# A change to a kernel

A Trainium2 kernel in raw Bass. Each change is traced through the code before it is run; then its result is given, and at the end why.

## The inputs

From the reference program:

~~~python
kernel_name = 'mk_dlrm_tower_d1_rec_r8_7f5029'
~~~

The reference program's inputs, by name, type and shape:

~~~text
dense_ctx: float32 [512, 16]
ids: int32 [512, 39]
tbl_0: float32 [125000, 32]
tbl_1: float32 [1000, 32]
tbl_2: float32 [1250, 32]
tbl_3: float32 [1000, 32]
tbl_4: float32 [1250, 32]
tbl_5: float32 [1250, 32]
tbl_6: float32 [12500, 32]
tbl_7: float32 [1250, 32]
tbl_8: float32 [1250, 32]
tbl_9: float32 [125000, 32]
tbl_10: float32 [1250, 32]
tbl_11: float32 [12500, 32]
tbl_12: float32 [1250, 32]
tbl_13: float32 [12500, 32]
tbl_14: float32 [12500, 32]
tbl_15: float32 [125000, 32]
tbl_16: float32 [1250, 32]
tbl_17: float32 [1000, 32]
tbl_18: float32 [125000, 32]
tbl_19: float32 [125000, 32]
tbl_20: float32 [1250, 32]
tbl_21: float32 [1250, 32]
tbl_22: float32 [12500, 32]
tbl_23: float32 [1250, 32]
tbl_24: float32 [1000, 32]
tbl_25: float32 [12500, 32]
tbl_26: float32 [1000, 32]
tbl_27: float32 [12500, 32]
tbl_28: float32 [1000, 32]
tbl_29: float32 [125000, 32]
tbl_30: float32 [1000, 32]
tbl_31: float32 [12500, 32]
tbl_32: float32 [1250, 32]
tbl_33: float32 [1250, 32]
tbl_34: float32 [1000, 32]
tbl_35: float32 [1250, 32]
tbl_36: float32 [12500, 32]
tbl_37: float32 [12500, 32]
tbl_38: float32 [1000, 32]
W_top1: float32 [757, 512]
b_top1: float32 [512]
W_top2: float32 [512, 256]
b_top2: float32 [256]
W_top3: float32 [256, 1]
L0_rec_w: float32 [32, 741, 32]
~~~

## The kernel

This version passes the check below.

~~~python
import concourse.bass as bass
from concourse import mybir
from contextlib import ExitStack
F = 39
D = 32
B = 512
P = 128
BT = B // P
Q = P // D
NBLK = (F + Q - 1) // Q
ROWS = [125000, 1000, 1250, 1000, 1250, 1250, 12500, 1250, 1250, 125000, 1250, 12500, 1250, 12500, 12500, 125000, 1250,
        1000, 125000, 125000, 1250, 1250, 12500, 1250, 1000, 12500, 1000, 12500, 1000, 125000, 1000, 12500, 1250, 1250,
        1000, 1250, 12500, 12500, 1000]
KH = 125
ORDER = sorted(range(F), key=lambda f: ROWS[f])[:Q]
ORDER += [f for f in range(F) if f not in ORDER]
J = max(ROWS[f] for f in ORDER[:Q]) // KH
NPAIR = F * (F - 1) // 2
DENSE = 16
H1, H2 = 512, 256
def pair_index(i, j):
    return i * F - i * (i + 1) // 2 + (j - i - 1)
def plan():
    chunks = []
    for f in range(F):
        n = f // Q
        cross = [(m, [(f, tuple(range(Q)))]) for m in range(n)]
        for m in range(0, n - 1, 2):
            chunks.append((f, cross[m:m + 2]))
        if n % 2:
            if f % 2:
                chunks.append((f, [(n - 1, [(f - 1, tuple(range(Q)))]), cross[n - 1]]))
            elif f == F - 1:
                chunks.append((f, [cross[n - 1], (n, [(Q * n + 1, (0,)), (Q * n + 2, (1,)), (Q * n, (2,))])]))
        if f % Q == Q - 1:
            a = Q * n
            chunks.append((f, [(n, [(a + 1, (0, 2, 3))]), (n, [(a + 2, (0,)), (a, (3,)), (a + 3, (2,))])]))
    return chunks
CHUNKS = plan()
TILES = [t for _, tiles in CHUNKS for t in tiles]
PARTS = [(m, f, qs) for m, parts in TILES for f, qs in parts]
NT, NW = len(TILES), len(PARTS)
FIRST_TILE = [sum(len(t) for _, t in CHUNKS[:k]) for k in range(len(CHUNKS) + 1)]
FIRST_PART = [sum(len(p) for _, t in CHUNKS[:k] for _, p in t) for k in range(len(CHUNKS) + 1)]
PIECE = 15
NPIECE = (NW + PIECE - 1) // PIECE
WC = PIECE * P // Q
ROWS_T = P // Q
KT = (NT + ROWS_T - 1) // ROWS_T
NBATCH = (NT + Q - 1) // Q
TBUF, WRING, EHL, NAT = 3, 3, 3, 3
PRODS = 5
NFIRST = 21
FLUSH = (2, 4, 5)
def z_row(t, q):
    return t // ROWS_T, D * (t % Q) + Q * ((t % ROWS_T) // Q) + q
def batch_of(t):
    return t // Q
def last_chunk_of(batch):
    last = min(Q * batch + Q, NT) - 1
    return next(k for k in range(len(CHUNKS)) if FIRST_TILE[k + 1] > last)
def steps():
    out = [("table",), ("onehot", 0), ("table low",), ("onehot", 1)]
    for j in range(J):
        if j + 2 < J:
            out.append(("onehot", j + 2))
        out.append(("slice", j))
        if j == 0:
            out.append(("consts",))
    out += [("weights", 0), ("picked",), ("weights", 1), ("hot low",)]
    piece = 2
    layer1 = [(done, (use, m)) for use, done in enumerate(FLUSH) for m in range(H1 // P)]
    next_layer1 = 0
    first_use = [next((k for k, c in enumerate(CHUNKS) if any(g == f for _, p in c[1] for g, _ in p)), len(CHUNKS))
                 for f in range(F)]
    need = [min(first_use[f:]) for f in range(F)]
    split, stack = Q, 0
    def stacked():
        nonlocal stack
        out.append(("feature", stack))
        stack += 1
        if stack > Q and (stack % Q == 0 or stack == F):
            out.append(("block", (stack - 1) // Q))
    for k in range(len(CHUNKS)):
        while split < F and need[split] <= k + AHEAD_SPLIT:
            if split - stack >= EHL - 1:
                stacked()
            else:
                out.append(("split", split))
                split += 1
        while stack < F and need[stack] <= k + AHEAD_STACK:
            stacked()
        if piece < NPIECE and k % W_CHUNKS == 0:
            out.append(("weights", piece))
            piece += 1
        out.append(("chunk", k))
        if layer1 and k >= max(last_chunk_of(layer1[0][0] * ROWS_T // Q - 1) + 5, next_layer1):
            out.append(("layer1", *layer1.pop(0)[1]))
            next_layer1 = k + LAYER1_GAP
    for _, unit in layer1:
        out.append(("layer1", *unit))
    return out
LAYER1_GAP = 3
TOP_AT = 30
W_CHUNKS = 2
WBUF = 2
AHEAD_SPLIT = 5
AHEAD_STACK = 3
STEPS = steps()
SPARE = [s for s in STEPS if s[0] in ("feature", "block", "layer1")]
USE = {s: n for n, s in enumerate(SPARE)}
EARLY = sum(s in USE for s in STEPS[:STEPS.index(("chunk", 0))])
def bank_of(n):
    return 0 if n >= EARLY else n % (1 + 2 * TBUF)
def use_before(n):
    return max((m for m in range(n) if bank_of(m) == bank_of(n)), default=None)
def tower(nc, dense_t, ids_t, tables, hot_ids, hot_rows, pick_c, w_dense, w1_z, w1_dense, b1_t, w2_t, b2_t, w3_t, ident_c, select_c, out):
    fp32 = mybir.dt.float32
    fp32r = mybir.dt.float32r
    bf16 = mybir.dt.bfloat16
    fp16 = mybir.dt.float16
    int32 = mybir.dt.int32
    ALU = mybir.AluOpType
    ACT = mybir.ActivationFunctionType
    w_split = nc.dram_tensor("w_split", (NPIECE, 2, P, WC), fp32, kind="Internal").ap()
    ctx = ExitStack()
    with ctx:
        def sb(name, shape, dt=fp32):
            return ctx.enter_context(nc.sbuf_tensor(name, shape, dt))
        def sem(name):
            return ctx.enter_context(nc.semaphore(name))
        ids = sb("ids_sb", [P, (F - Q) * BT], mybir.dt.int32)
        e_nat = sb("e_nat", [P, NAT, BT, Q, D])
        e_parts = sb("e_parts", [P, EHL, BT, 2, 2, D], fp32r)
        e_stack_first = sb("e_stack_first", [P, NFIRST, B], fp32r)
        e_blk = sb("e_blk", [P, NBLK, B])
        w_raw = sb("w_raw", [P, WBUF, WC])
        w_parts = sb("w_parts", [P, WBUF, 2, WC], fp32r)
        w_ring = sb("w_ring", [P, WRING, PIECE, P], fp32r)
        prod = sb("prod", [P, PRODS, 2, B])
        z = sb("z", [P, KT, B])
        w1 = sb("w1", [P, KT, H1])
        w1d = sb("w1d", [DENSE, H1])
        dense = sb("dense", [DENSE, B])
        w2 = sb("w2", [P, H1 // P, H2])
        w3 = sb("w3", [P, H2 // P])
        b1 = sb("b1", [P, H1 // P])
        b2 = sb("b2", [P, H2 // P])
        h1 = sb("h1", [P, H1 // P, B])
        h2 = prod[:, 0]
        y = prod[0:1, 1, 0, :]
        ident = sb("ident", [P, P])
        select = sb("select", [P, 2 * D - Q])
        ident_r = sb("ident_r", [P, P], fp32r)
        with ExitStack() as early:
            def early_sb(name, shape, dt):
                return early.enter_context(nc.sbuf_tensor(name, shape, dt))
            table = early_sb("table", [KH, Q, J, D], fp32)
            table_parts = early_sb("table_parts", [KH, 3, Q, J, D], bf16)
            hot_ids_16 = early_sb("hot_ids_16", [KH, Q * B], fp16)
            row_of = early_sb("row_of", [KH, J], fp32)
            pick_in = early_sb("pick_in", [P, 2, P], fp32)
            pick = early_sb("pick", [P, 2, P], fp32r)
            e_high_t = early_sb("e_high_t", [P, B], fp32r)
            e_low_t = early_sb("e_low_t", [P, B], fp32r)
        e_stack_late = sb("e_stack_late", [P, F - NFIRST, B], fp32r)
        hot_ids_in = h1[0:KH].rearrange("p a b -> p (a b)").bitcast(int32)
        onehot = z[0:KH].rearrange("p a b -> p (a b)").bitcast(bf16).rearrange("p (a b) -> p a b", a=KT // 2)
        def e_stack(f):
            return e_stack_first[:, f, :] if f < NFIRST else e_stack_late[:, f - NFIRST, :]
        t_ps = [ctx.enter_context(nc.psum_tensor(f"t_ps{i}", [P, 2, B], fp32)) for i in range(TBUF)]
        z_ps = ctx.enter_context(nc.psum_tensor("z_ps", [P, B], fp32))
        spare = ctx.enter_context(nc.psum_tensor("spare", [P, B], fp32))
        h1_ps = [t_ps[m // 2][:, m % 2, :] for m in range(H1 // P)]
        h2_ps = [t_ps[2][:, m, :] for m in range(H2 // P)]
        y_ps = z_ps[0:1, :]
        ids_in = sem("ids_in")
        row_of_in = sem("row_of_in")
        consts_in = sem("consts_in")
        top_in = sem("top_in")
        table_in = sem("table_in")
        hot_ids_arrived = sem("hot_ids_arrived")
        pick_ready = sem("pick_ready")
        table_high = sem("table_high")
        table_rest = sem("table_rest")
        table_mid = sem("table_mid")
        table_low = sem("table_low")
        hot_ids_ready = sem("hot_ids_ready")
        onehot_ready = sem("onehot_ready")
        onehot_used = sem("onehot_used")
        picked_out = sem("picked_out")
        hot_high = sem("hot_high")
        hot_low = sem("hot_low")
        gathered = [sem(f"gathered{f}") for f in range(F)]
        pad_zeroed = sem("pad_zeroed")
        e_high = sem("e_high")
        e_low = sem("e_low")
        spare_filled = sem("spare_filled")
        spare_out = sem("spare_out")
        w_raw_in = [sem(f"w_raw_in{i}") for i in range(WBUF)]
        w_high = sem("w_high")
        w_low = sem("w_low")
        w_saved = [sem(f"w_saved{i}") for i in range(WBUF)]
        w_loaded = [sem(f"w_loaded{i}") for i in range(WRING)]
        t_ready = sem("t_ready")
        prod_ready = sem("prod_ready")
        summed = sem("summed")
        z_out = sem("z_out")
        h1_sum = sem("h1_sum")
        h1_added = sem("h1_added")
        h1_ready = sem("h1_ready")
        h2_sum = sem("h2_sum")
        h2_ready = sem("h2_ready")
        y_sum = sem("y_sum")
        y_ready = sem("y_ready")
        y_stored = sem("y_stored")
        def bank(step):
            at = bank_of(USE[step]) - 1
            return spare[:] if at < 0 else t_ps[at // 2][:, at % 2, :]
        def rows_twice(f):
            rows = e_nat[:, f // Q % NAT, :, f % Q, :]
            return bass.AP(rows.tensor, rows.offset, [rows.ap[0], rows.ap[1], [0, 2], rows.ap[2]])
        block = ctx.enter_context(nc.Block())
        @block.gpsimd
        def _(pool):
            nc.gpsimd.memset(e_blk[P - D:P, NBLK - 1, :], 0.0).then_inc(pad_zeroed, 1)
            pool.wait_ge(ids_in, 16)
            def gather(f):
                if f % Q == 0 and f // Q > NAT:
                    pool.wait_ge(spare_filled, USE["block", f // Q - NAT] + 1)
                for bt in range(BT):
                    at = (f - Q) * BT + bt
                    pool.indirect_dma_start(
                        out=e_nat[:, f // Q % NAT, bt, f % Q, :], out_offset=None, in_=tables[ORDER[f]],
                        in_offset=bass.IndirectOffsetOnAxis(ap=ids[:, at:at + 1], axis=0),
                    ).then_inc(gathered[f], 16)
            for f in range(Q, F):
                gather(f)
        @block.sync
        def _(sp):
            def raw(i):
                sp.dma_start(w_raw[:, i % WBUF, :], w_dense[i]).then_inc(w_raw_in[i % WBUF], 16)
            def load(i):
                sp.wait_ge(w_saved[i % WBUF], 16 * (i // WBUF + 1))
                if i >= WRING:
                    last = PIECE * (i - WRING + 1)
                    sp.wait_ge(t_ready, next(k for k in range(len(CHUNKS)) if FIRST_PART[k + 1] >= last) + 1)
                for s in range(2):
                    piece = w_split[i, s]
                    twice = bass.AP(piece.tensor, piece.offset, [[0, 2], [Q * WC, D], [1, Q * WC]])
                    sp.dma_start(w_ring[2 * D * s:2 * D * (s + 1), i % WRING].bitcast(fp32).rearrange("p a b -> p (a b)"),
                                 twice).then_inc(w_loaded[i % WRING], 16)
            sp.dma_start(ids[:], ids_t).then_inc(ids_in, 16)
            for q in range(Q):
                sp.dma_start(table[:, q], tables[ORDER[q]].rearrange("(p j) x -> p j x", p=KH)).then_inc(table_in, 16)
            every = bass.AP(hot_ids.tensor, hot_ids.offset, [[0, KH], [1, Q * B]])
            sp.dma_start(hot_ids_in, every).then_inc(hot_ids_arrived, 16)
            sp.dma_start(row_of[:], hot_rows).then_inc(row_of_in, 16)
            sp.dma_start(pick_in[:], pick_c).then_inc(consts_in, 16)
            sp.dma_start(ident[:], ident_c).then_inc(consts_in, 16)
            sp.dma_start(select[:], select_c).then_inc(consts_in, 16)
            raw(0)
            raw(1)
            loaded = 0
            for step in STEPS:
                if step[0] == "weights":
                    i = step[1]
                    sp.wait_ge(w_high, i + 1)
                    sp.wait_ge(w_low, i + 1)
                    sp.dma_start(w_split[i].rearrange("s p x -> p s x"),
                                 w_parts[:, i % WBUF].bitcast(fp32)).then_inc(w_saved[i % WBUF], 16)
                    if i + WBUF < NPIECE:
                        raw(i + WBUF)
                    if loaded < min(i, WRING):
                        load(loaded)
                        loaded += 1
                elif step[0] == "chunk":
                    if WRING <= loaded < NPIECE and FIRST_PART[step[1]] >= PIECE * (loaded - WRING + 1):
                        load(loaded)
                        loaded += 1
                    if step[1] == TOP_AT:
                        sp.wait_ge(hot_ids_ready, 1)
                        for tile, source in ((w1, w1_z), (w1d, w1_dense), (dense, dense_t), (w2, w2_t), (w3, w3_t),
                                             (b1, b1_t), (b2, b2_t)):
                            sp.dma_start(tile[:], source).then_inc(top_in, 16)
            sp.wait_ge(y_ready, 1)
            sp.dma_start(out.rearrange("b o -> o b"), y).then_inc(y_stored, 16)
            sp.wait_ge(y_stored, 16)
        @block.scalar
        def _(act):
            z_taken = 0
            top_waited = False
            def take_z():
                nonlocal z_taken
                last = min(ROWS_T // Q * (z_taken + 1), NBATCH)
                act.wait_ge(summed, last)
                nc.scalar.copy(z[:, z_taken, :], z_ps[:]).then_inc(z_out, 1)
                z_taken += 1
            for step in STEPS:
                if step[0] == "weights":
                    i = step[1]
                    act.wait_ge(w_raw_in[i % WBUF], 16 * (i // WBUF + 1))
                    if i >= WBUF:
                        act.wait_ge(w_saved[i % WBUF], 16 * (i // WBUF))
                    nc.scalar.copy(w_parts[:, i % WBUF, 0, :], w_raw[:, i % WBUF, :]).then_inc(w_high, 1)
                elif step[0] == "split":
                    f = step[1]
                    act.wait_ge(gathered[f], 16 * BT)
                    if f - Q >= EHL:
                        act.wait_ge(spare_filled, USE["feature", f - EHL] + 1)
                    nc.scalar.copy(e_parts[:, f % EHL, :, :, 0, :], rows_twice(f)).then_inc(e_high, 1)
                elif step[0] == "feature":
                    f = step[1]
                    act.wait_ge(spare_filled, USE[step] + 1)
                    nc.scalar.copy(e_stack(f), bank(step)).then_inc(spare_out, 1)
                elif step[0] == "table":
                    act.wait_ge(table_in, 16 * Q)
                    nc.scalar.copy(table_parts[:, 0], table[:]).then_inc(table_high, 1)
                    act.wait_ge(table_rest, 1)
                    nc.scalar.copy(table_parts[:, 1], table[:]).then_inc(table_mid, 1)
                elif step[0] == "picked":
                    act.wait_ge(onehot_used, J)
                    nc.scalar.copy(e_blk[:, 0, :], z_ps[:]).then_inc(picked_out, 1)
                    nc.scalar.copy(e_high_t[:], z_ps[:]).then_inc(hot_high, 1)
                elif step[0] == "block":
                    n = step[1]
                    rows = min(F - Q * n, Q) * D
                    act.wait_ge(spare_filled, USE[step] + 1)
                    nc.scalar.copy(e_blk[0:rows, n, :], bank(step)[0:rows, :]).then_inc(spare_out, 1)
                elif step[0] == "layer1" and step[1] == 0:
                    m = step[2]
                    if not top_waited:
                        act.wait_ge(top_in, 16 * 7)
                        top_waited = True
                    act.wait_ge(spare_filled, USE[step] + 1)
                    nc.scalar.activation(h1[:, m, :], spare[:], ACT.Identity, bias=b1[:, m:m + 1]).then_inc(spare_out, 1)
                elif step[0] == "chunk":
                    if z_taken < KT - 1 and step[1] >= last_chunk_of(ROWS_T // Q * (z_taken + 1) - 1) + 3:
                        take_z()
            while z_taken < KT:
                take_z()
            for m in range(H1 // P):
                act.wait_ge(h1_added, m + 1)
                nc.scalar.activation(h1[:, m, :], h1[:, m, :], ACT.Relu).then_inc(h1_ready, 1)
            for m in range(H2 // P):
                act.wait_ge(h2_sum, m + 1)
                nc.scalar.activation(h2[:, m, :], h2_ps[m], ACT.Relu, bias=b2[:, m:m + 1]).then_inc(h2_ready, 1)
            act.wait_ge(y_sum, 1)
            nc.scalar.copy(y, y_ps).then_inc(y_ready, 1)
        @block.vector
        def _(dve):
            dve.wait_ge(pad_zeroed, 1)
            seen = set()
            for step in STEPS:
                if step[0] == "table":
                    dve.wait_ge(table_high, 1)
                    nc.vector.tensor_tensor(table[:], table[:], table_parts[:, 0], ALU.subtract).then_inc(table_rest, 1)
                    dve.wait_ge(hot_ids_arrived, 16)
                    nc.vector.tensor_copy(hot_ids_16[:], hot_ids_in).then_inc(hot_ids_ready, 1)
                    dve.wait_ge(row_of_in, 16)
                elif step[0] == "onehot":
                    j = step[1]
                    dve.wait_ge(hot_ids_ready, 1)
                    if j >= KT // 2:
                        dve.wait_ge(onehot_used, j - KT // 2 + 1)
                    nc.vector.tensor_scalar(onehot[:, j % (KT // 2), :], hot_ids_16[:], row_of[:, j:j + 1], None,
                                            ALU.is_equal).then_inc(onehot_ready, 1)
                elif step[0] == "table low":
                    dve.wait_ge(table_mid, 1)
                    nc.vector.tensor_tensor(table_parts[:, 2], table[:], table_parts[:, 1],
                                            ALU.subtract).then_inc(table_low, 1)
                elif step[0] == "consts":
                    dve.wait_ge(consts_in, 16 * 3)
                    nc.vector.tensor_copy(ident_r[:], ident[:])
                    nc.vector.tensor_copy(pick[:], pick_in[:]).then_inc(pick_ready, 1)
                elif step[0] == "hot low":
                    dve.wait_ge(hot_high, 1)
                    nc.vector.tensor_tensor(e_low_t[:], e_blk[:, 0, :], e_high_t[:].bitcast(fp32),
                                            ALU.subtract).then_inc(hot_low, 1)
                elif step[0] == "weights":
                    i = step[1]
                    dve.wait_ge(w_high, i + 1)
                    nc.vector.tensor_tensor(w_parts[:, i % WBUF, 1, :], w_raw[:, i % WBUF, :],
                                            w_parts[:, i % WBUF, 0, :].bitcast(fp32), ALU.subtract).then_inc(w_low, 1)
                elif step[0] == "split":
                    f = step[1]
                    dve.wait_ge(e_high, f - Q + 1)
                    nc.vector.tensor_tensor(e_parts[:, f % EHL, :, :, 1, :], rows_twice(f),
                                            e_parts[:, f % EHL, :, :, 0, :].bitcast(fp32), ALU.subtract).then_inc(e_low, 1)
                elif step[0] == "chunk":
                    k = step[1]
                    tiles = CHUNKS[k][1]
                    first, n = tiles[0][0], len(tiles)
                    by = e_blk[:, first:first + 2, :]
                    if tiles[-1][0] == first:
                        by = e_blk[:, first:first + 1, :].to_broadcast([P, n, B])
                    dve.wait_ge(t_ready, k + 1)
                    for m in sorted({m for m, _ in tiles} - seen):
                        if m == 0:
                            dve.wait_ge(picked_out, 1)
                        else:
                            dve.wait_ge(spare_out, USE["block", m] + 1)
                        seen.add(m)
                    if k >= PRODS:
                        dve.wait_ge(summed, batch_of(FIRST_TILE[k - PRODS + 1] - 1) + 1)
                    nc.vector.tensor_tensor(prod[:, k % PRODS, 0:n, :], t_ps[k % TBUF][:, 0:n, :], by,
                                            ALU.mult).then_inc(prod_ready, 1)
                elif step[0] == "layer1" and step[1] > 0:
                    m = step[2]
                    dve.wait_ge(spare_filled, USE[step] + 1)
                    nc.vector.tensor_tensor(h1[:, m, :], spare[:], h1[:, m, :], ALU.add).then_inc(spare_out, 1)
            for m in range(H1 // P):
                dve.wait_ge(h1_sum, m + 1)
                nc.vector.tensor_tensor(h1[:, m, :], h1_ps[m], h1[:, m, :], ALU.add).then_inc(h1_added, 1)
        @block.tensor
        def _(pe):
            batches = 0
            def sums(upto):
                nonlocal batches
                while batches < NBATCH and last_chunk_of(batches) < upto:
                    b = batches
                    pe.wait_ge(prod_ready, last_chunk_of(b) + 1)
                    per = ROWS_T // Q
                    if b == 0:
                        pe.wait_ge(hot_high, 1)
                    elif b % per == 0:
                        pe.wait_ge(z_out, b // per)
                    for t in range(Q * b, min(Q * b + Q, NT)):
                        k = next(k for k in range(len(CHUNKS)) if FIRST_TILE[k + 1] > t)
                        g, at = t % Q, Q * (b % per)
                        last = nc.tensor.matmul(z_ps[D * g:D * (g + 1), :], select[:, D - Q - at:2 * D - Q - at],
                                                prod[:, k % PRODS, t - FIRST_TILE[k], :],
                                                start=(b % per == 0), stop=(b % per == per - 1 or t + Q >= NT))
                    last.then_inc(summed, 1)
                    batches += 1
            def spare_free(step):
                if use_before(USE[step]) is not None:
                    pe.wait_ge(spare_out, use_before(USE[step]) + 1)
            stacks = 0
            top_waited = False
            for step in STEPS:
                if step[0] == "slice":
                    j = step[1]
                    if j == 0:
                        pe.wait_ge(table_low, 1)
                    pe.wait_ge(onehot_ready, j + 1)
                    for i in range(3):
                        for q in range(Q):
                            last = nc.tensor.matmul(z_ps[D * q:D * (q + 1), :], table_parts[:, i, q, j, :],
                                                    onehot[:, j % (KT // 2), q * B:(q + 1) * B],
                                                    start=(j == 0 and i == 0), stop=(j == J - 1 and i == 2))
                    last.then_inc(onehot_used, 1)
                elif step[0] == "feature" and step[1] < Q:
                    f = step[1]
                    if f == 0:
                        pe.wait_ge(pick_ready, 1)
                        pe.wait_ge(hot_low, 1)
                    spare_free(step)
                    rows = slice(D * (f % Q), D * (f % Q + 1))
                    nc.tensor.matmul(bank(step), pick[rows, 0, :], e_high_t[rows, :], start=True, stop=False)
                    nc.tensor.matmul(bank(step), pick[rows, 1, :], e_low_t[rows, :], start=False,
                                     stop=True).then_inc(spare_filled, 1)
                elif step[0] == "feature":
                    f = step[1]
                    pe.wait_ge(e_low, f - Q + 1)
                    spare_free(step)
                    for bt in range(BT):
                        parts = e_parts[:, f % EHL, bt].rearrange("p r s x -> p (r s x)")
                        last = nc.tensor.matmul(bank(step)[:, bt * P:(bt + 1) * P], parts, ident_r[:], start=True, stop=True)
                    last.then_inc(spare_filled, 1)
                elif step[0] == "block":
                    n = step[1]
                    fs = min(F - Q * n, Q)
                    spare_free(step)
                    for bt in range(BT):
                        last = nc.tensor.transpose(bank(step)[0:fs * D, bt * P:(bt + 1) * P],
                                                   e_nat[:, n % NAT, bt, 0:fs, :].rearrange("p f x -> p (f x)"), ident[:])
                    last.then_inc(spare_filled, 1)
                elif step[0] == "layer1":
                    use, m = step[1:]
                    cols = slice(m * P, (m + 1) * P)
                    if not top_waited:
                        pe.wait_ge(top_in, 16 * 7)
                        top_waited = True
                    spare_free(step)
                    pe.wait_ge(z_out, FLUSH[use])
                    kts = range(FLUSH[use - 1] if use else 0, FLUSH[use])
                    if use == 0:
                        nc.tensor.matmul(spare[:], w1d[:, cols], dense[:], start=True, stop=False)
                    for kt in kts:
                        last = nc.tensor.matmul(spare[:], w1[:, kt, cols], z[:, kt, :],
                                                start=(use > 0 and kt == kts[0]), stop=(kt == kts[-1]))
                    last.then_inc(spare_filled, 1)
                elif step[0] == "chunk":
                    k = step[1]
                    sums(k - TBUF + 1)
                    if k >= TBUF:
                        pe.wait_ge(prod_ready, k - TBUF + 1)
                    else:
                        uses = [n for n in range(EARLY) if bank_of(n) in (1 + 2 * k, 2 + 2 * k)]
                        if uses:
                            pe.wait_ge(spare_out, uses[-1] + 1)
                    part = FIRST_PART[k]
                    for n, (m, parts) in enumerate(CHUNKS[k][1]):
                        for at, (f, qs) in enumerate(parts):
                            i = part // PIECE
                            if part % PIECE == 0:
                                pe.wait_ge(w_loaded[i % WRING], 32 * (i // WRING + 1))
                            if USE["feature", f] + 1 > stacks:
                                stacks = USE["feature", f] + 1
                                pe.wait_ge(spare_out, stacks)
                            last = nc.tensor.matmul(t_ps[k % TBUF][:, n, :], w_ring[:, i % WRING, part % PIECE, :],
                                                    e_stack(f), start=(at == 0), stop=(at == len(parts) - 1))
                            part += 1
                    last.then_inc(t_ready, 1)
            sums(len(CHUNKS))
            pe.wait_ge(z_out, KT)
            for m in range(H1 // P):
                for kt in range(FLUSH[-1], KT):
                    last = nc.tensor.matmul(h1_ps[m], w1[:, kt, m * P:(m + 1) * P], z[:, kt, :],
                                            start=(kt == FLUSH[-1]), stop=(kt == KT - 1))
                last.then_inc(h1_sum, 1)
            for kt in range(H1 // P):
                pe.wait_ge(h1_ready, kt + 1)
                for m in range(H2 // P):
                    last = nc.tensor.matmul(h2_ps[m], w2[:, kt, m * P:(m + 1) * P], h1[:, kt, :],
                                            start=(kt == 0), stop=(kt == H1 // P - 1))
                    if kt == H1 // P - 1:
                        last.then_inc(h2_sum, 1)
            for m in range(H2 // P):
                pe.wait_ge(h2_ready, m + 1)
                last = nc.tensor.matmul(y_ps, w3[:, m:m + 1], h2[:, m, :], start=(m == 0), stop=(m == H2 // P - 1))
            last.then_inc(y_sum, 1)
def lay_out(inputs):
    import numpy as np
    def array(name):
        return np.ascontiguousarray(inputs[name])
    arrays = {f"tbl_{f}": array(f"tbl_{f}") for f in range(F)}
    ids = array("ids")[:, ORDER]
    arrays["hot_ids"] = np.ascontiguousarray(ids.T[:Q].reshape(1, Q * B))
    arrays["ids"] = np.ascontiguousarray(ids.reshape(BT, P, F).transpose(1, 2, 0)[:, Q:].reshape(P, -1))
    arrays["dense"] = np.ascontiguousarray(array("dense_ctx").T)
    w = array("L0_rec_w")
    parts = np.zeros((D, NPIECE * PIECE, Q, D), w.dtype)
    for n, (m, f, qs) in enumerate(PARTS):
        for q in qs:
            a, b = ORDER[f], ORDER[Q * m + q]
            parts[:, n, q, :] = w[:, pair_index(b, a), :] if b < a else w[:, pair_index(a, b), :].T
    arrays["w"] = np.ascontiguousarray(parts.reshape(D, NPIECE, Q * WC).transpose(1, 0, 2).reshape(NPIECE, P, WC))
    w1 = array("W_top1")
    w1_z = np.zeros((P, KT, H1), w1.dtype)
    for t, (m, parts_) in enumerate(TILES):
        kt = z_row(t, 0)[0]
        for f, qs in parts_:
            for q in qs:
                a, b = ORDER[f], ORDER[Q * m + q]
                w1_z[z_row(t, q)[1], kt] = w1[pair_index(min(a, b), max(a, b))]
    arrays["w1_z"] = w1_z
    arrays["w1_dense"] = np.ascontiguousarray(w1[NPAIR:])
    arrays["b1"] = np.ascontiguousarray(array("b_top1").reshape(H1 // P, P).T)
    arrays["w2"] = np.ascontiguousarray(array("W_top2").reshape(H1 // P, P, H2).transpose(1, 0, 2))
    arrays["b2"] = np.ascontiguousarray(array("b_top2").reshape(H2 // P, P).T)
    arrays["w3"] = np.ascontiguousarray(array("W_top3").reshape(H2 // P, P).T)
    arrays["ident"] = np.eye(P, dtype=np.float32)
    select = np.zeros((P, 2 * D - Q), np.float32)
    for q in range(Q):
        select[D * q:D * (q + 1), D - Q + q] = 1.0
    arrays["select"] = select
    arrays["hot_rows"] = np.arange(KH * J, dtype=np.float32).reshape(KH, J)
    pick = np.zeros((Q, D, 2, 2, 2, D), np.float32)
    for s in range(2):
        for x in range(D):
            pick[:, x, s, :, s, x] = 1.0
    arrays["pick"] = pick.reshape(P, 2, P)
    return arrays
def kernel(**inputs):
    import concourse.bacc as _bacc
    from concourse import mybir as _mybir
    from concourse.bass_utils import run_bass_kernel_spmd as _run
    nc = _bacc.Bacc("TRN2", target_bir_lowering=False, num_devices=1)
    arrays = {f"in_{name}": a for name, a in lay_out(inputs).items()}
    aps = {name: nc.dram_tensor(name, a.shape, _mybir.dt.from_np(a.dtype), kind="ExternalInput").ap()
           for name, a in arrays.items()}
    out = nc.dram_tensor("out_y", (B, 1), _mybir.dt.float32, kind="ExternalOutput").ap()
    tower(nc, aps["in_dense"], aps["in_ids"], [aps[f"in_tbl_{f}"] for f in range(F)],
          aps["in_hot_ids"], aps["in_hot_rows"], aps["in_pick"], aps["in_w"], aps["in_w1_z"],
          aps["in_w1_dense"], aps["in_b1"], aps["in_w2"], aps["in_b2"], aps["in_w3"], aps["in_ident"],
          aps["in_select"], out)
    r = _run(nc, [arrays], core_ids=[0])
    return r.results[0]["out_y"]
~~~

## The check

Each version is built for the chip and then run in the instruction-level simulator with its race detector on. The run must end, and the outputs must be finite and agree with the reference within bounds. A version can fail by a data race, a semaphore race, a deadlock, NaN or inf, wrong values, a read of memory that it has not written, or a refusal by the build. The simulator fills memory that was never written with NaN and refuses most reads of bytes that still belong to an earlier tile.

## Change 1, to the kernel above

~~~diff
--- before.py
+++ after.py
@@ -51,7 +51,7 @@
 TBUF, WRING, EHL, NAT = 3, 3, 3, 3
 PRODS = 5
 NFIRST = 21
-FLUSH = (2, 4, 5)
+FLUSH = (2, 4)
 def z_row(t, q):
     return t // ROWS_T, D * (t % Q) + Q * ((t % ROWS_T) // Q) + q
 def batch_of(t):
~~~

### Trace

1. The diff has one hunk: `FLUSH = (2, 4, 5)` becomes `(2, 4)`. It alters the `layer1` list in `steps()`, hence `SPARE`, `USE` and the `spare_filled`/`spare_out` counts. It also alters `FLUSH[use]` in the PE's layer1 step, and the final `range(FLUSH[-1], KT)` into `h1_ps` (the `t_ps[0]` and `t_ps[1]` banks). No buffer changes shape.

2. Sizes. Cross tiles number 4·(0+…+8)+3·9 = 171. Nine chunks with f%4==3 add 18, and f=38 adds one, so NT = 190. Every chunk holds two tiles, so there are 95 chunks. ROWS_T = 32, KT = 6, NBATCH = 48.

3. Are all k-tiles still summed once? Use 0 takes `range(0, 2)` plus the dense product and use 1 takes `range(2, 4)`. The final loop was `range(5, 6)` and is now `range(4, 6)`. Before: 0-1, 2-3, 4, 5. After: 0-1, 2-3, 4-5. Each of `w1[:, kt]` and `z[:, kt]` for kt 0..5 is used once. Coverage is complete and only the rounding order moves.

4. Flags of the final group: `start=(kt == FLUSH[-1])` is true at 4, and `stop=(kt == KT - 1)` at 5. Each m has its own bank, `t_ps[m // 2][:, m % 2, :]` with 512 fp32 columns. The Trainium skill's PSUM page says the first matmul clears the written bits of its bank and later ones accumulate. kt=4 clears and overwrites, kt=5 adds, and no other group is open in the bank.

5. Are `z[:, 4]` and `z[:, 5]` written by then? `pe.wait_ge(z_out, KT)` needs 6 increments, each attached to an ACT copy of one k-tile. `w1[:, 4]` arrives under `top_in`, waited for at 16·7 at the first layer1 step. Both operands are ready. The 30 tiles of z[5] leave no unwritten rows, because each select matmul writes all 32 columns of its group, zeros included.

6. Schedule. Use 0 starts at last_chunk_of(15)+5 = 31+5 = 36, giving chunks 36, 39, 42, 45. Use 1 starts at 63+5 = 68, giving 68, 71, 74, 77. The removed use 2 was at 84, 87, 90, 93. Nothing is left for the trailing loop, and positions before 84 are unchanged. `EARLY` counts only steps before chunk 0, so the bank rotation is unchanged.

7. Do spare counts still match? `USE` is enumerated from the new `SPARE`. Any feature or block after chunk 84 is renumbered with its removed predecessors' increments gone too. SP, ACT, DVE and PE walk the same `STEPS`, and each remaining step of `SPARE` raises `spare_filled` and `spare_out` once. For bank 0, `spare_free` waits for `use_before + 1`, so PE, reader, PE alternate even where ACT and DVE both raise `spare_out`. The counts close.

8. Did the removed waits order something else? The PE lost `pe.wait_ge(z_out, 5)`. Batch 40 still has `pe.wait_ge(z_out, b // per)`, that is 5, before it overwrites `z_ps`. ACT takes that tile at step chunk 79+3 = 82. Batch 40 ends in chunk 81, so it is summed at chunk 84, after the PE work that ACT needs before that point. No cycle arises.

9. Is the last h1 addition safe? DVE writes `h1[:, m, :]` in use 1, by step 77 for m=3, and reads it again after `dve.wait_ge(h1_sum, m + 1)`. The skill's VectorE page warns that same-engine read-after-write is not safe by itself. Here many chunk multiplications follow on DVE, their `prod_ready` reaches 95 for the PE, then `summed`, `z_out` 6 and `h1_sum`. The stale-tail hazard is for consecutive operations, which these are not; the DRAIN also holds each next DVE operation until the pipe empties. The distance is larger than with use 2 at step 93. It closes.

10. Bank reuse at the end: the final matmuls overwrite `t_ps[0]` and `t_ps[1]`. `sums(95)` waits for `prod_ready` 95, so the DVE reads have finished. PE filling bank m+1 while DVE reads bank m touches different banks. `h1_added`, `h1_ready` and `h2_sum` keep their counts of 4, 4 and 2.

11. Weighing: no fault found. The riskiest new access is the final matmul's read of `z[:, 4]`, closed by `pe.wait_ge(z_out, KT)`. The change merely moves k-tile 4 from the spare bank to the tail, at a cost in tail time. The forecast is a pass.

Verdict before the run: it passes the check (chance of passing: 96 in 100).

### Result

The version passed the check.

## Why change 1 passed

A near version deadlocked:

~~~text
DeadlockException: Deadlock detected!
simulate(): machine quiescent with 5 timeline(s) still parked — deadlock:
  Core 0: SP waits for ACT, ACT waits for SP.
  Core 0: SP is stuck at I-567 (EventSemaphore, just before kernel.py:270): w_high (Sem163) is 13 and must be >= 14. ACT I-766 (TensorCopy, kernel.py:305) would add 1, but comes 6 instructions after I-757, where ACT is stuck.
  Core 0: ACT is stuck at I-757 (EventSemaphore, just before kernel.py:336): top_in (Sem103) is 0 and must be >= 112. SP I-574 (DMACopy, kernel.py:285) would add 16, but comes 5 instructions after I-567, where SP is stuck; 6 more instructions would add to it.
[cut]
~~~

From that version to this one:

~~~diff
--- before.py
+++ after.py
@@ -52,5 +52,5 @@
 PRODS = 5
 NFIRST = 21
-FLUSH = (1, 3, 5)
+FLUSH = (2, 4)
 def z_row(t, q):
     return t // ROWS_T, D * (t % Q) + Q * ((t % ROWS_T) // Q) + q
~~~

The place closest to breaking is the first layer1 step, where PE and ACT wait for `top_in` at 16·7 = 112. SP issues those seven loads only at the chunk step equal to `TOP_AT = 30`. The leading 2 in `FLUSH = (2, 4)` keeps that order: `last_chunk_of(2 * 8 - 1)` is chunk 31, and with +5 the first layer1 follows chunk 36. Everything SP needs before its loads, including `w_high` 14 for the last piece, 13, at chunk 22, comes before that layer1 step on the other engines. The dropped 5 leaves this first position alone, and the closing `range(FLUSH[-1], KT)` takes k-tiles 4 and 5 after `z_out` reaches 6.

With `FLUSH = (1, 3, 5)` batch 7 ends in chunk 15, so the first layer1 follows chunk 20. ACT stops there on `top_in`, which is 0. Pieces follow `W_CHUNKS = 2` from piece 2 at chunk 0, so piece 13 falls at chunk 22. SP needs `w_high` 14 for it, and ACT would raise that only after its wait: the printed cycle of I-567 and I-757, with `top_in` needing 112. The rule comes from the code and the message. Chip behaviour is not run.

The trace in hindsight. The forecast was right. Step 6 carries the deciding number, first use after chunk 36, but no step compares it with `TOP_AT = 30`. Step 5 closes on "waited for at 16·7 at the first layer1 step" without asking whether SP can reach its loads by then; the comparison of 30 with 36 closes it. Step 11 therefore names `z[:, 4]` as riskiest and misses the risk that the near version met.

Step 9 is false in "the DRAIN also holds each next DVE operation until the pipe empties": the VectorE page says that an unheld operation starts earlier and that the DRAIN does not make a same-engine read-after-write safe. Its other ground stands, since DVE multiplications lie between. The simulator pass settles the counts of steps 7 and 10 there, not the chip.

To carry over. When a flush schedule moves in a kernel whose engines walk one step list, compare the first step that waits for a late load with the step at which the loading queue issues it, and check that nothing the queue needs before that comes after the wait.
